# A change to a kernel

A Trainium2 kernel in raw Bass. Each change is traced through the code before it is run; then its result is given, and at the end why.

## The inputs

The reference program's inputs, by name, type and shape:

~~~text
r_dense_t: float32 [2048, 256]
ids: int32 [2048, 26]
tbl_0: float32 [12500, 64]
tbl_1: float32 [1250, 64]
tbl_2: float32 [125000, 64]
tbl_3: float32 [1000, 64]
tbl_4: float32 [1000, 64]
tbl_5: float32 [12500, 64]
tbl_6: float32 [1000, 64]
tbl_7: float32 [1250, 64]
tbl_8: float32 [12500, 64]
tbl_9: float32 [125000, 64]
tbl_10: float32 [1250, 64]
tbl_11: float32 [12500, 64]
tbl_12: float32 [1250, 64]
tbl_13: float32 [12500, 64]
tbl_14: float32 [1250, 64]
tbl_15: float32 [1250, 64]
tbl_16: float32 [1250, 64]
tbl_17: float32 [125000, 64]
tbl_18: float32 [1000, 64]
tbl_19: float32 [12500, 64]
tbl_20: float32 [1000, 64]
tbl_21: float32 [1000, 64]
tbl_22: float32 [12500, 64]
tbl_23: float32 [1250, 64]
tbl_24: float32 [12500, 64]
tbl_25: float32 [1250, 64]
W_top1: float32 [768, 512]
b_top1: float32 [512]
W_top2: float32 [512, 256]
b_top2: float32 [256]
W_top3: float32 [256, 1]
L0_rec_Wd: float32 [128, 256]
L0_rec_gd: float32 [128]
L0_rec_bd: float32 [128]
L0_rec_Ws: float32 [128, 64]
L0_rec_gs: float32 [128]
L0_rec_bs: float32 [128]
L0_rec_Wsi: float32 [32, 26]
L0_rec_gsi: float32 [32]
L0_rec_bsi: float32 [32]
L0_rec_Wl: float32 [512, 528]
L0_rec_gl: float32 [512]
L0_rec_bl: float32 [512]
~~~

## The kernel

This version passes the check below. Parts that the changes do not touch are left out, as marked.

~~~python
from contextlib import ExitStack
import numpy as np
import concourse.bass as bass
from concourse import mybir
F32 = mybir.dt.float32
F32R = mybir.dt.float32r
I32 = mybir.dt.int32
ALU = mybir.AluOpType
ACT = mybir.ActivationFunctionType
AX = mybir.AxisListType
P = 128
NF = 26
DS = 64
E = 128
PJ = 32
DD = 256
KOUT = 512
KUSE = 384
H1, H2 = 512, 256
EPS = 1e-5
BATCH = 2048
SUPERS = 4
ITERS = 4
SUPER = BATCH // SUPERS
GROUP = 64
TILES = GROUP * NF // P
CHUNKS = [(0, 4), (4, 7), (7, 10), (10, 13)]
STEPS = ITERS * len(CHUNKS)
BS = GROUP // 4
QC = PJ + 2
TW = 4 * PJ + 8
NG = PJ // 4
OFF = [sum(4 * (4 * h + 3) for h in range(g)) for g in range(NG + 1)]
XOFF, ROFF, SXOFF, ONEOFF = OFF[NG], OFF[NG] + PJ, OFF[NG] + 2 * PJ, OFF[NG] + 2 * PJ + 1
FCH = 5
FEAT = FCH * P
WINDOW = 6
BM = ONEOFF - 4 * P + 1
VECS, VN = {}, 0
for _name, _n in (("gs", 1), ("gd", 1), ("bd", 1), ("gr", 1), ("ga", FCH), ("gb", FCH), ("ba", FCH), ("bb", FCH),
                  ("gl", 3), ("bl", 3), ("b1", 4), ("b2", 2), ("w3", 2), ("rowmask", 4)):
    VECS[_name] = (VN, _n)
    VN += _n
def first_sample(i):
    return P * i // NF
def last_sample(i):
    return (P * i + P - 1) // NF
def u_pieces(k):
    out = []
    for i in range(TILES):
        a, b = max(first_sample(i), BS * k), min(last_sample(i) + 1, BS * (k + 1))
        if a < b:
            out.append((i, a, b))
    return out
def parts(name, last, each, slots):
    total, out, at = last * each, [], 0
    for i in range(len(slots)):
        end = total * (i + 1) // len(slots)
        items = []
        while at < end:
            k = at // each
            stop = min(end, (k + 1) * each)
            items.append((name, k, at - k * each, stop - k * each))
            at = stop
        out.append((slots[i], items))
    return out
SLOTS = [[] for _ in range(2 * STEPS)]
for _at, _items in ([(0, [("dense_turn", 0), ("dense_turn", 1)]), (1, [("dense_product", 0)]),
                     (2, [("x_sums", 0)]), (3, [("x_spread", 0)]),
                     (4, [("turn_gram", 0), ("turn_gram", 1)]), (5, [("turn_gram", 2), ("turn_gram", 3)]),
                     (6, [("turn_gram", 4), ("turn_gram", 5)]), (7, [("turn_gram", 6)]),
                     (8, [("turn_gram", 7), ("turn_gram", 8)]), (9, [("turn_gram", 9)]),
                     (10, [("turn_feat", 0), ("turn_feat", 1)]),
                     (11, [("turn_feat", 2), ("turn_feat", 3)]), (12, [("turn_feat", 4)])]
                    + parts("linear", 4, 15, range(13, 19))
                    + [(19, [("turn_dense", 0)]), (20, [("turn_dense", 1), ("turn_z", 0)]),
                       (21, [("turn_z", 1), ("turn_z", 2)])]
                    + parts("layer1", 4, 15, range(22, 28)) + parts("layer2", 2, 12, range(28, 31))
                    + [(31, [("layer3", 0), ("sum_x", 0)])]):
    SLOTS[_at] += _items
OF_THIS_SUPER = ("sum_x", "dense_turn", "dense_product", "x_sums", "x_spread", "move_early")
EARLY = 3
PRODUCTS = {"linear": 15, "layer1": 15, "layer2": 12}
def readers(late):
    slots = [[] for _ in range(2 * STEPS)]
    for at, items in enumerate(SLOTS):
        for name, k, *cut in items:
            for part, (stage, by) in late.items():
                if stage == name and (not cut or cut[1] == PRODUCTS[name]):
                    slots[at + by].append((part, k))
    return slots
def run_slot(stage, slots, at, s, b):
    for name, *args in slots[at]:
        if name == "sum_x" and b is None:
            continue
        of = s if name in OF_THIS_SUPER else b
        if of is not None:
            stage[name](of, *args)
def after(s, n, k=1):
    return not isinstance(s, int) or STEPS * s + n >= k
def back_to(s, n):
    if n >= 0:
        return (s, n) if not isinstance(s, int) or s < SUPERS else None
    if isinstance(s, int) and s == 0:
        return None
    return (s - 1, n + STEPS)
def build(nc, a, out):
    ctx = ExitStack()
    with ctx:
        def sb(name, shape, dt=F32):
            return ctx.enter_context(nc.sbuf_tensor(name, shape, dt))
        def psum(name, shape):
            return ctx.enter_context(nc.psum_tensor(name, shape, F32))
        def sem(name):
            return ctx.enter_context(nc.semaphore(name))
# ... lines 116 to 119 left out
        ps_b = [psum(f"ps_b{i}", [P, 512]) for i in range(2)]
        big = sb("big", [P, 3 * P + TILES * WINDOW])
        ident, center, blockmask = big[:, 0:P], big[:, P:2 * P], big[:, 2 * P:3 * P]
        window = big[:, 3 * P:].rearrange("p (i w) -> p i w", w=WINDOW)
        small = sb("small", [PJ, PJ + NF])
# ... lines 125 to 128 left out
        def vec(name):
            at, n = VECS[name]
            return vecs[:, at:at + n]
# ... lines 132 to 149 left out
        b1z = sb("b1z", [P, 4])
# ... lines 151 to 163 left out
        gram_all, gram_early = sb("gram_all", [P, PJ + 8, P]), sb("gram_early", [P, PJ + 8, 2, 4 * EARLY])
        dense = sb("dense", [P, 4, DD])
        d_hi, d_lo = sb("d_hi", [P, 2, 512], F32R), sb("d_lo", [P, 2, 512], F32R)
        xa, xb = sb("xa", [P, 512]), sb("xb", [P, 512])
        std_x, rstd_x = sb("std_x", [P, 4]), sb("rstd_x", [P, 4])
        xt = sb("xt", [P, 4, P])
        feat = sb("feat", [P, 4, FEAT])
        f_hi, f_lo = sb("f_hi", [P, FCH, 512], F32R), sb("f_lo", [P, FCH, 512], F32R)
        stats, mv = sb("stats", [P, 4, 6]), sb("mv", [P, 4, 2])
        std_o, rstd_o = sb("std_o", [P, 4]), sb("rstd_o", [P, 4])
        zn = sb("zn", [P, 4, KUSE])
        z_hi, z_lo = sb("z_hi", [P, 3, 512], F32R), sb("z_lo", [P, 3, 512], F32R)
        yrow = sb("yrow", [1, 512])
        shift_t = prod[:].rearrange("p w d -> p (w d)").rearrange("p (k e) -> p k e", k=4)
        w_raw = feat[:].rearrange("p j f -> p (j f)").rearrange("p (c m) -> p c m", c=5)
        zn_flat = zn[:].rearrange("p j k -> p (j k)")
        w2_raw = zn_flat[:, 0:4 * H2].rearrange("p (c m) -> p c m", c=4)
        bmat = zn_flat[:, 4 * H2:4 * H2 + FCH * BM].rearrange("p (c m) -> p c m", c=FCH)
        spread = scaled[0:NF].rearrange("p i g d -> p i (g d)")
        h1_hi, h1_lo = f_hi[:, 0:4, :], f_lo[:, 0:4, :]
        h2 = zn_flat[:, 0:2 * 512].rearrange("p (m b) -> p m b", m=2)
        h1f = [feat[:, m, 0:512] for m in range(4)]
        s_ids, s_dense, s_out = sem("ids_loaded"), sem("dense_loaded"), sem("out_stored")
        s_const, s_vecs, s_wl, s_w1, s_w2 = (sem("front_weights_loaded"), sem("vectors_loaded"), sem("wl_loaded"),
# ... lines 188 to 190 left out
        s_row = [[sem(f"rows_landed_{b}_{i}") for i in range(TILES)] for b in range(2)]
        pp, dp, pw, dw, s_chain = (sem("prep_pe"), sem("prep_dve"), sem("back_weights_pe"), sem("back_weights_dve"),
                                   sem("prep_chain"))
        s_tr, s_t, s_u, s_y, s_z = sem("embt_done"), sem("t_done"), sem("u_done"), sem("y_done"), sem("gram_done")
        s_dt, s_xp, s_xv, s_xs = sem("dense_turned"), sem("x_product"), sem("x_variance"), sem("rstd_x_spread")
        s_q, s_sx, s_ft, s_o = sem("gram_turned"), sem("sum_x_done"), sem("feat_turned"), sem("block_out")
        s_zt, s_et, s_h1, s_h2, s_yo = (sem("z_turned"), sem("dense_turned_again"), sem("h1_product"),
                                        sem("h2_product"), sem("y_product"))
        s_yfree = sem("y_row_free")
        a_tr, a_std, a_hi, a_sq, a_sdy, a_z = (sem("embt_copied"), sem("std_s_ready"), sem("u_high"), sem("y_squared"),
                                               sem("std_y_ready"), sem("gram_copied"))
        a_dh, a_xs, a_xd = sem("dense_high"), sem("x_squared"), sem("std_x_ready")
        a_f, a_fh, a_sdo, a_zn, a_zh, a_eh = (sem("feat_by_act"), sem("feat_high"), sem("std_o_ready"), sem("z_ready"),
                                              sem("z_high"), sem("dense_high_again"))
        a_h1, a_h2, a_yo = sem("h1_ready"), sem("h2_ready"), sem("y_row_ready")
        d_prod, d_var, d_rs, d_sc, d_lo_u = (sem("t_times_s"), sem("var_s_ready"), sem("rstd_s_ready"),
                                             sem("rows_scaled"), sem("u_low"))
        d_vy, d_ry, d_t, d_x = sem("var_y_ready"), sem("rstd_y_ready"), sem("tvec_ready"), sem("x_in_tvec")
        d_dl, d_xr, d_xr2, d_dg, d_xn, d_xt = (sem("dense_low"), sem("rstd_x_ready"), sem("rstd_x_copied"), sem("rstd_x_on_diagonal"),
                                        sem("x_normed"), sem("xt_ready"))
        d_early = sem("early_moved")
        d_f, d_fl, d_bn, d_ag, d_ro, d_zl, d_el = (sem("feat_by_dve"), sem("feat_low"), sem("stats_ready"),
                                                   sem("mean_var_ready"), sem("rstd_o_ready"), sem("z_low"),
                                                   sem("dense_low_again"))
        d_h1h, d_h1l = sem("h1_high"), sem("h1_low")
        block = ctx.enter_context(nc.Block())
        def own_block(b, j):
            return b[:, 256 * (j % 2):256 * (j % 2 + 1)].rearrange("t (c j p) -> t c j p", c=2, j=4)[:, :, j, :]
        def gram_place(n, g):
            it, k = divmod(n, 4)
            return 32 * it + 16 * g + 4 * k
        @block.sync
        def _(sp):
            sp.dma_start(ids[:], a["ids"]).then_inc(s_ids, 16)
            sp.dma_start(base[:], a["c_base"]).then_inc(s_ids, 16)
            sp.dma_start(big[:], a["c_big"]).then_inc(s_const, 16)
            sp.dma_start(wsd[:], a["Wsd"]).then_inc(s_const, 16)
# ... lines 228 to 231 left out
            def load_dense(s):
                sp.dma_start(dense[:], a["dense"][bass.ds(s * P, P), :, :]).then_inc(s_dense, 16)
            def store(b):
                sp.wait_ge(a_yo, b + 2)
                sp.dma_start(out[bass.ds(b, 1), :], yrow[0:1, :]).then_inc(s_out, 16)
                sp.wait_ge(s_out, 16 * b + 16)
                sp.sem_inc(s_yfree, 1)
# ... lines 239 to 281 left out
        def _(pe):
            def triple(dst, stationary, moving, first, last):
                (sh, sl), (mh, ml) = stationary, moving
                pe.matmul(dst, sh, mh, start=first, stop=False)
                pe.matmul(dst, sh, ml, start=False, stop=False)
                return pe.matmul(dst, sl, mh, start=False, stop=last)
# ... lines 288 to 300 left out
            def shift_rows():
                pe.wait_ge(dw, 1)
                for c in range(FCH):
                    mm = pe.matmul(ps_b[0][0:BM, :], bmat[:, c, :], w_raw[:, c, :], start=(c == 0), stop=(c == FCH - 1))
                mm.then_inc(pw, 1)
            def shift_layer1():
                pe.wait_ge(s_w1, 16)
                for m in range(4):
                    for c in range(3):
                        mm = pe.matmul(ps_b[1][:, m:m + 1], w_raw[:, c, m * P:(m + 1) * P], bl[:, c:c + 1],
                                       start=(c == 0), stop=(c == 2))
                mm.then_inc(pw, 1)
            def turn_rows(s, n):
                it, c = divmod(n, 4)
                i0, i1 = CHUNKS[c]
                if after(s, n):
                    pe.wait_ge(d_prod, s * STEPS + n)
                for i in range(i0, i1):
                    pe.wait_ge(s_row[it % 2][i], 64 * s + 32 * (it // 2 + 1))
                    mm = pe.transpose(ps_t[:, (i - i0) * P:(i - i0 + 1) * P],
                                      emb[it % 2][:, i, :, :].rearrange("p g d -> p (g d)"), ident)
                mm.then_inc(s_tr, 1)
            def times_gram(s, n):
                i0, i1 = CHUNKS[n % 4]
                pe.wait_ge(a_tr, s * STEPS + n + 1)
                for i in range(i1 - i0):
                    mm = pe.matmul(ps_t[:, i * P:(i + 1) * P], embt[:, i * P:(i + 1) * P], gram2[:],
                                   start=True, stop=True)
                mm.then_inc(s_t, 1)
# ... lines 330 to 343 left out
            def project(s, n, g):
                pe.wait_ge(a_hi, s * 2 * STEPS + 2 * n + g + 1)
                pe.wait_ge(d_lo_u, s * 2 * STEPS + 2 * n + g + 1)
                if after(s, n):
                    pe.wait_ge(d_t, s * 2 * STEPS + 2 * n + g - 1)
                pe.matmul(ps_y[g][:, :], wg_hi[:], upair[:, g, :], start=True, stop=False)
                pe.matmul(ps_y[g][:, :], wg_lo[:], ushift[:, g, :], start=False, stop=True).then_inc(s_y, 1)
            def gram_y(s, n, g):
                pe.wait_ge(d_x, s * STEPS + n + 1)
                pe.wait_ge(d_t, s * 2 * STEPS + 2 * n + g + 1)
                if after(s, n + g):
                    pe.wait_ge(a_z, s * 2 * STEPS + 2 * n + g)
                for t in range(4):
                    tv = tvec[:, n % 2, g, t, :]
                    mm = pe.matmul(ps_z[:, t // 2, (t % 2) * TW:(t % 2 + 1) * TW], tv[:, 0:4 * PJ], tv,
                                   start=True, stop=True)
                mm.then_inc(s_z, 1)
            def dense_turn(s, c):
                if c == 0:
                    pe.wait_ge(s_dense, 16 if isinstance(s, int) else 32 * s)
                if c == 0 and not isinstance(s, int):
                    pe.wait_ge(d_f, 6 * (s - 1) + 1)
                if c == 1 and not isinstance(s, int):
                    pe.wait_ge(a_yo, s)
                for j in range(4):
                    mm = pe.transpose(ps_b[1 - c][:, j * P:(j + 1) * P], dense[:, j, c * P:(c + 1) * P], ident)
                mm.then_inc(s_dt, 1)
            def dense_product(s, _):
                pe.wait_ge(d_dl, 2 * s + 2)
                for c in range(2):
                    mm = triple(ps_b[1][:, :], (wd_hi[:, c, :], wd_lo[:, c, :]), (d_hi[:, c, :], d_lo[:, c, :]),
                                c == 0, c == 1)
                mm.then_inc(s_xp, 1)
            def x_sums(s, _):
                pe.wait_ge(a_xs, s + 1)
                for j in range(4):
                    mm = pe.matmul(ps_b[0][:, j:j + 1], xa[:, j * P:(j + 1) * P], ones[:, 0:1], start=True, stop=True)
                mm.then_inc(s_xv, 1)
            def x_spread(s, _):
                pe.wait_ge(d_dg, s + 1)
                pe.matmul(ps_b[0][:, :], ones[:], xa[:], start=True, stop=True).then_inc(s_xs, 1)
            def sum_x(b, _):
                if not isinstance(b, int):
                    pe.wait_ge(a_h2, 2 * b)
                for j in range(4):
                    mm = pe.matmul(ps_b[1][:, j:j + 1], xt[:, j, :], ones[:, 0:1], start=True, stop=True)
                mm.then_inc(s_sx, 1)
            def turn_gram(b, q):
                if q == 0:
                    pe.wait_ge(a_z, 2 * STEPS * (b + 1))
                    pe.wait_ge(d_early, b + 1)
                    if isinstance(b, int):
                        pe.wait_ge(a_yo, b + 1)
                    else:
                        pe.wait_ge(d_xt, b + 2)
                elif q % 2:
                    pe.wait_ge(d_f, 6 * b + (q - 1) // 2 + 1)
                else:
                    pe.wait_ge(a_f, 5 * b + q // 2)
                for m in range(4):
                    mm = pe.transpose(ps_b[q % 2][:, m * P:(m + 1) * P], gram_all[:, 4 * q + m, :], ident)
                mm.then_inc(s_q, 1)
            def turn_feat(b, c):
                if c == 0:
                    pe.wait_ge(a_f, 5 * b + 5)
                    pe.wait_ge(d_f, 6 * b + 6)
                if c >= 2:
                    pe.wait_ge(d_fl, FCH * b + c - 1)
                for j in range(4):
                    mm = pe.transpose(ps_b[c % 2][:, j * P:(j + 1) * P], feat[:, j, c * P:(c + 1) * P], ident)
                mm.then_inc(s_ft, 1)
            def products(dst, count, first, last, operands, done):
                for at in range(first, last):
                    c, i = divmod(at, 3)
                    mm = pe.matmul(dst, *operands(c, i), start=(at == 0), stop=(at == count - 1))
                if last == count:
                    mm.then_inc(done, 1)
            def linear(b, j, first, last):
                if first == 0:
                    pe.wait_ge(d_fl, FCH * b + FCH)
                    if j >= 2:
                        pe.wait_ge(a_zn, 4 * b + j - 1)
                r = slice(j * P, (j + 1) * P)
                products(ps_b[1 - j % 2][:, :], 15, first, last,
                         lambda c, i: ((f_hi, f_hi, f_lo)[i][:, c, r], (wl_hi, wl_lo, wl_hi)[i][:, c, :]), s_o)
            def turn_dense(b, c):
                if c == 0:
                    pe.wait_ge(s_dense, 32 * b + 48 if not isinstance(b, int) else 32 * SUPERS)
                pe.wait_ge(a_zn, 4 * b + 3 + c)
                for j in range(4):
                    mm = pe.transpose(ps_b[1 - c][:, j * P:(j + 1) * P], dense[:, j, c * P:(c + 1) * P], ident)
                mm.then_inc(s_et, 1)
            def turn_z(b, c):
                if c < 2:
                    pe.wait_ge(d_el, 2 * b + c + 1)
                else:
                    pe.wait_ge(d_zl, 3 * b + 1)
                if c == 0:
                    pe.wait_ge(a_zn, 4 * b + 4)
                for j in range(4):
                    mm = pe.transpose(ps_b[1 - c % 2][:, j * P:(j + 1) * P], zn[:, j, c * P:(c + 1) * P], ident)
                mm.then_inc(s_zt, 1)
            def layer1(b, m, first, last):
                if first == 0:
                    if m == 0:
                        pe.wait_ge(d_zl, 3 * b + 2)
                    elif m == 1:
                        pe.wait_ge(d_zl, 3 * b + 3)
                    else:
                        pe.wait_ge(a_h1, 4 * b + m - 1)
                if first < 12 <= last - 1 or first == 12:
                    pe.wait_ge(d_zl, 3 * b + 3)
                r = slice(m * P, (m + 1) * P)
                products(ps_b[m % 2][:, :], 15, first, last,
                         lambda c, i: ((w1_hi, w1_hi, w1_lo)[i][:, (c + 3) % 5, r],
                                       (d_hi, d_lo, d_hi)[i][:, c, :] if c < 2 else (z_hi, z_lo, z_hi)[i][:, c - 2, :]),
                         s_h1)
            def layer2(b, m, first, last):
                if first == 0:
                    pe.wait_ge(a_h1, 4 * b + 3 + m)
                if m == 0:
                    pe.wait_ge(d_h1l, 4 * b + min(4, (last - 1) // 3 + 1))
                r = slice(m * P, (m + 1) * P)
                products(ps_b[m][:, :], 12, first, last,
                         lambda c, i: ((w2_hi, w2_hi, w2_lo)[i][:, c, r], (h1_hi, h1_lo, h1_hi)[i][:, c, :]), s_h2)
            def layer3(b, _):
                for m in range(2):
                    pe.wait_ge(a_h2, 2 * b + m + 1)
                    mm = pe.matmul(ps_b[0][0:1, :], w3[:, m:m + 1], h2[:, m, :], start=(m == 0), stop=(m == 1))
                mm.then_inc(s_yo, 1)
            stage = {"dense_turn": dense_turn, "dense_product": dense_product, "x_sums": x_sums, "x_spread": x_spread,
                     "sum_x": sum_x, "turn_gram": turn_gram, "turn_feat": turn_feat, "linear": linear,
                     "turn_z": turn_z, "turn_dense": turn_dense, "layer1": layer1, "layer2": layer2, "layer3": layer3}
            def steps(s, b, count=STEPS):
                front = s if not isinstance(s, int) or s < SUPERS else None
                for n in range(count):
                    now, last, older = back_to(s, n), back_to(s, n - 1), back_to(s, n - 2)
                    if now:
                        turn_rows(*now)
                    if last:
                        mix_features(*last)
                    run_slot(stage, SLOTS, 2 * n, front, b)
                    if now:
                        times_gram(*now)
                    if older:
                        gram_y(*older, 0)
                    if b is None and n == 3:
                        shift_rows()
                    if b is None and n == 10:
                        shift_layer1()
                    run_slot(stage, SLOTS, 2 * n + 1, front, b)
                    if last:
                        project(*last, 0)
                        project(*last, 1)
                    if older:
                        gram_y(*older, 1)
            steps(0, None)
            pe.wait_ge(dw, 3)
            sum_x(0, 0)
# ... lines 503 to 506 left out
        def _(act):
            def copy(dst, src, done=None):
                ins = nc.scalar.activation(dst, src, ACT.Copy)
                if done is not None:
                    ins.then_inc(done, 1)
            def copy_turned(s, n):
                i0, i1 = CHUNKS[n % 4]
                w = (i1 - i0) * P
                act.wait_ge(s_tr, s * STEPS + n + 1)
                nc.scalar.activation(embt[:, 0:w], ps_t[:, 0:w], ACT.Copy).then_inc(a_tr, 1)
            def root_s(s, n):
                i0, i1 = CHUNKS[n % 4]
                w = 2 * (i1 - i0)
                act.wait_ge(d_var, s * STEPS + n + 1)
                nc.scalar.activation(std_s[:, 0:w], var_s[:, 0:w], ACT.Sqrt, bias=eps[:, 0:1],
                                     scale=1.0 / E).then_inc(a_std, 1)
            def u_high(s, n, g):
                act.wait_ge(s_u, s * STEPS + n + 1)
                nc.scalar.activation(upair[0:DS, g, :], ps_u[DS * g:DS * g + DS, :], ACT.Copy)
                nc.scalar.activation(ushift[0:DS, g, :], ps_u[DS * g:DS * g + DS, :], ACT.Copy).then_inc(a_hi, 1)
            def square_y(s, n, g):
                act.wait_ge(s_y, s * 2 * STEPS + 2 * n + g + 1)
                if after(s, n):
                    act.wait_ge(d_vy, s * 2 * STEPS + 2 * n + g - 1)
                nc.scalar.activation(ysq[:, g, :], ps_y[g][:, :], ACT.Square).then_inc(a_sq, 1)
            def root_y(s, n, g):
                act.wait_ge(d_vy, s * 2 * STEPS + 2 * n + g + 1)
                nc.scalar.activation(std_y[:, g, :], var_y[:, g, :], ACT.Sqrt, bias=eps[:, 0:1],
                                     scale=1.0 / PJ).then_inc(a_sdy, 1)
            def copy_gram(s, n, g):
                act.wait_ge(s_z, s * 2 * STEPS + 2 * n + g + 1)
                if n == EARLY and g == 0 and not isinstance(s, int):
                    act.wait_ge(s_q, (NG + 2) * s)
                if n < EARLY:
                    dst = gram_early[:, :, g, 4 * n:4 * n + 4]
                else:
                    dst = gram_all[:, :, gram_place(n, g):gram_place(n, g) + 4]
                src = ps_z[:, :, 0:2 * TW].rearrange("p b (t q) -> p b t q", t=2)
                for j in range(4):
                    r = slice(32 * j, 32 * j + 32)
                    nc.scalar.activation(dst[r, 0:PJ, :].rearrange("p q (b t) -> p b t q", b=2),
                                         src[r, :, :, PJ * j:PJ * (j + 1)], ACT.Copy)
                nc.scalar.activation(dst[:, PJ:PJ + 8, :].rearrange("p q (b t) -> p b t q", b=2),
                                     src[:, :, :, 4 * PJ:TW], ACT.Copy).then_inc(a_z, 1)
            def dense_turn(s, c):
                act.wait_ge(s_dt, 2 * s + c + 1)
                nc.scalar.activation(d_hi[:, c, :], ps_b[1 - c][:, :], ACT.Copy).then_inc(a_dh, 1)
            def dense_product(s, _):
                act.wait_ge(s_xp, s + 1)
                nc.scalar.activation(xa[:], ps_b[1][:, :], ACT.Square).then_inc(a_xs, 1)
            def x_sums(s, _):
                act.wait_ge(s_xv, s + 1)
                nc.scalar.activation(std_x[:], ps_b[0][:, 0:4], ACT.Sqrt, bias=eps[:, 0:1], scale=1.0 / E).then_inc(a_xd, 1)
            def turn_gram(b, q):
                if q % 2:
                    return
                act.wait_ge(s_q, (NG + 2) * b + q + 1)
                src = ps_b[0]
                if q < NG:
                    w = 4 * q + 3
                    dst = feat[:, :, OFF[q]:OFF[q] + 4 * w].rearrange("t j (m p) -> t m j p", m=4)
                    last = nc.scalar.activation(dst, src[:, :].rearrange("t (m j p) -> t m j p", m=4, j=4)[:, :, :, 0:w],
                                                ACT.Copy)
                else:
                    for j in range(2):
                        last = nc.scalar.activation(feat[:, j, XOFF:XOFF + 2 * PJ].rearrange("t (c p) -> t c p", c=2),
                                                    own_block(src, j), ACT.Copy)
                last.then_inc(a_f, 1)
            def turn_feat(b, c):
                act.wait_ge(s_ft, FCH * b + c + 1)
                nc.scalar.activation(f_hi[:, c, :], ps_b[c % 2][:, :], ACT.Copy).then_inc(a_fh, 1)
            def linear_root(b, j):
                act.wait_ge(d_ag, 4 * b + j + 1)
                nc.scalar.activation(std_o[:, j:j + 1], mv[:, j, 1:2], ACT.Sqrt, bias=eps[:, 0:1]).then_inc(a_sdo, 1)
            def linear_out(b, j):
                act.wait_ge(d_ro, 4 * b + j + 1)
                nc.scalar.activation(zn[:, j, :], ps_b[1 - j % 2][:, 0:KUSE], ACT.Copy,
                                     scale=rstd_o[:, j:j + 1]).then_inc(a_zn, 1)
            def turn_z(b, c):
                act.wait_ge(s_zt, 3 * b + c + 1)
                nc.scalar.activation(z_hi[:, c, :], ps_b[1 - c % 2][:, :], ACT.Copy).then_inc(a_zh, 1)
            def turn_dense(b, c):
                act.wait_ge(s_et, 2 * b + c + 1)
                nc.scalar.activation(d_hi[:, c, :], ps_b[1 - c][:, :], ACT.Copy).then_inc(a_eh, 1)
            def layer1(b, m):
                act.wait_ge(s_h1, 4 * b + m + 1)
                nc.scalar.activation(h1f[m], ps_b[m % 2][:, :], ACT.Relu, bias=b1z[:, m:m + 1]).then_inc(a_h1, 1)
            def layer2(b, m):
                act.wait_ge(s_h2, 2 * b + m + 1)
                nc.scalar.activation(h2[:, m, :], ps_b[m][:, :], ACT.Relu, bias=b2[:, m:m + 1]).then_inc(a_h2, 1)
            def layer3(b, _):
                act.wait_ge(s_yo, b + 1)
                act.wait_ge(s_yfree, b + 1)
                nc.scalar.activation(yrow[0:1, :].rearrange("o (t j) -> o t j", j=4),
                                     ps_b[0][0:1, :].rearrange("o (j t) -> o t j", j=4), ACT.Copy).then_inc(a_yo, 1)
            slots = readers({"dense_turn": ("dense_turn", 0), "dense_product": ("dense_product", 0),
                             "x_sums": ("x_sums", 0), "turn_gram": ("turn_gram", 0), "turn_feat": ("turn_feat", 0),
                             "linear_root": ("linear", 1), "linear_out": ("linear", 2), "turn_z": ("turn_z", 0),
                             "turn_dense": ("turn_dense", 0), "layer1": ("layer1", 0), "layer2": ("layer2", 0),
                             "layer3": ("layer3", 0)})
            stage = {"dense_turn": dense_turn, "dense_product": dense_product, "x_sums": x_sums,
                     "turn_gram": turn_gram, "turn_feat": turn_feat, "linear_root": linear_root,
                     "linear_out": linear_out, "turn_z": turn_z,
                     "turn_dense": turn_dense, "layer1": layer1, "layer2": layer2, "layer3": layer3}
            def steps(s, b, count=STEPS):
                front = s if not isinstance(s, int) or s < SUPERS else None
                for n in range(count):
                    now, last, older = back_to(s, n), back_to(s, n - 1), back_to(s, n - 2)
                    if now:
                        copy_turned(*now)
                    if older:
                        root_y(*older, 1)
                    if last:
                        u_high(*last, 0)
                        u_high(*last, 1)
                    run_slot(stage, slots, 2 * n, front, b)
                    if older:
                        copy_gram(*older, 0)
                    if now:
                        root_s(*now)
                    run_slot(stage, slots, 2 * n + 1, front, b)
                    if last:
                        square_y(*last, 0)
                        square_y(*last, 1)
                        root_y(*last, 0)
                    if older:
                        copy_gram(*older, 1)
            act.sem_inc(a_yo, 1)
            act.sem_inc(s_yfree, 1)
            act.wait_ge(dp, 2)
            steps(0, None)
            with act.Fori(1, SUPERS) as s:
                steps(s, s - 1)
            steps(SUPERS, SUPERS - 1)
        @block.vector
        def _(dve):
            V = nc.vector
            chain = [0]
            def link(ins):
                chain[0] += 1
                ins.then_inc(s_chain, 1)
                dve.wait_ge(s_chain, chain[0])
            def pair(hi, lo, src):
                link(V.tensor_copy(hi, src))
                return V.tensor_tensor(lo, src, hi.bitcast(F32), ALU.subtract)
# ... lines 652 to 668 left out
            H = slice(DS, P)
# ... lines 670 to 713 left out
            def weights_layer1(c):
                if c == 0:
                    dve.wait_ge(pw, 2)
                    link(V.tensor_tensor(b1z[:], ps_b[1][:, 0:4], b1, ALU.add))
                if c < 3:
                    link(V.tensor_scalar(w_raw[:, c, :], w_raw[:, c, :], gl[:, c:c + 1], None, ALU.mult))
                link(pair(w1_hi[:, c, :], w1_lo[:, c, :], w_raw[:, c, :]))
            def weights_layer2():
                dve.wait_ge(s_w2, 16)
                link(pair(w2_hi[:], w2_lo[:], w2_raw))
                link(V.memset(feat[:, :, ONEOFF:FEAT], 0.0))
                V.memset(feat[:, :, ONEOFF:ONEOFF + 1], 1.0).then_inc(dw, 1)
            def u_low(s, n, g):
                dve.wait_ge(a_hi, s * 2 * STEPS + 2 * n + g + 1)
                V.tensor_tensor(upair[DS:P, g, :], ps_u[DS * g:DS * g + DS, :],
                                upair[0:DS, g, :].bitcast(F32), ALU.subtract).then_inc(d_lo_u, 1)
            def variance_s(s, n):
                it, c = divmod(n, 4)
                i0, i1 = CHUNKS[c]
                w = 2 * (i1 - i0)
                dve.wait_ge(s_t, s * STEPS + n + 1)
                V.tensor_tensor(prod[:, 0:w, :], ps_t[:, 0:w * DS].rearrange("p (w d) -> p w d", d=DS),
                                emb[it % 2][:, i0:i1, :, :].rearrange("p i g d -> p (i g) d"),
                                ALU.mult).then_inc(d_prod, 1)
                dve.wait_ge(d_prod, s * STEPS + n + 1)
                V.tensor_reduce(var_s[:, 0:w], prod[:, 0:w, :], AX.X, ALU.add).then_inc(d_var, 1)
            def scale_s(s, n):
                it, c = divmod(n, 4)
                i0, i1 = CHUNKS[c]
                w = 2 * (i1 - i0)
                dve.wait_ge(a_std, s * STEPS + n + 1)
                V.reciprocal(rstd_s[:, 0:w], std_s[:, 0:w]).then_inc(d_rs, 1)
                dve.wait_ge(d_rs, s * STEPS + n + 1)
                V.tensor_tensor(scaled[:, i0:i1, :, :].rearrange("p i g d -> p (i g) d"),
                                emb[it % 2][:, i0:i1, :, :].rearrange("p i g d -> p (i g) d"),
                                rstd_s[:, 0:w].unsqueeze(2).to_broadcast([P, w, DS]), ALU.mult).then_inc(d_sc, 1)
            def variance_y(s, n, g):
                dve.wait_ge(a_sq, s * 2 * STEPS + 2 * n + g + 1)
                V.tensor_reduce(var_y[:, g, :], ysq[:, g, :].rearrange("p (s q) -> p s q", q=PJ), AX.X,
                                ALU.add).then_inc(d_vy, 1)
            def norm_y(s, n, g):
                dve.wait_ge(a_sdy, s * 2 * STEPS + 2 * n + g + 1)
                V.reciprocal(rstd_y[:, g, :], std_y[:, g, :]).then_inc(d_ry, 1)
                dve.wait_ge(d_ry, s * 2 * STEPS + 2 * n + g + 1)
                V.tensor_tensor(tvec[:, n % 2, g, :, 0:4 * PJ].rearrange("p t (j q) -> p t j q", j=4),
                                ps_y[g][:, :].rearrange("p (t j q) -> p t j q", t=4, j=4),
                                rstd_y[:, g, :].rearrange("p (t j) -> p t j", t=4).unsqueeze(3).to_broadcast(
                                    [P, 4, 4, PJ]), ALU.mult).then_inc(d_t, 1)
            def x_column(s, n):
                if n == 0:
                    dve.wait_ge(d_xt, s + 1)
                if after(s, n, 2):
                    dve.wait_ge(s_z, s * 2 * STEPS + 2 * n - 2)
                for g in range(2):
                    t0 = gram_place(n, g)
                    last = V.tensor_copy(tvec[:, n % 2, g, :, 4 * PJ:TW:2],
                                         xt[:, :, t0:t0 + 4].rearrange("p j t -> p t j"))
                last.then_inc(d_x, 1)
            def dense_turn(s, c):
                dve.wait_ge(a_dh, 2 * s + c + 1)
                V.tensor_tensor(d_lo[:, c, :], ps_b[1 - c][:, :], d_hi[:, c, :].bitcast(F32),
                                ALU.subtract).then_inc(d_dl, 1)
            def x_sums(s, _):
                dve.wait_ge(a_xd, s + 1)
                V.reciprocal(rstd_x[:], std_x[:]).then_inc(d_xr, 1)
                dve.wait_ge(d_xr, s + 1)
                V.tensor_tensor(xa[:].rearrange("p (j t) -> p j t", j=4), ident.unsqueeze(1).to_broadcast([P, 4, P]),
                                rstd_x[:].unsqueeze(2).to_broadcast([P, 4, P]), ALU.mult).then_inc(d_dg, 1)
            def x_spread(s, _):
                dve.wait_ge(s_xs, s + 1)
                V.tensor_copy(xb[:], ps_b[0][:, :]).then_inc(d_xr2, 1)
                dve.wait_ge(d_xr2, s + 1)
                V.tensor_tensor(xb[:], ps_b[1][:, :], xb[:], ALU.mult).then_inc(d_xn, 1)
                dve.wait_ge(d_xn, s + 1)
                V.tensor_scalar(xt[:].rearrange("p j t -> p (j t)"), xb[:], gd[:, 0:1], bd[:, 0:1],
                                ALU.mult, ALU.add).then_inc(d_xt, 1)
            def move_early(s):
                if not isinstance(s, int):
                    dve.wait_ge(s_q, (NG + 2) * s)
                dve.wait_ge(a_z, 2 * STEPS * s + 2 * EARLY)
                V.tensor_copy(gram_all[:, :, 0:32].rearrange("p q (g t) -> p q g t", g=2)[:, :, :, 0:4 * EARLY],
                              gram_early[:]).then_inc(d_early, 1)
            def sum_x(b, _):
                dve.wait_ge(s_sx, b + 1)
                V.tensor_copy(feat[:, :, SXOFF:SXOFF + 1].rearrange("t j o -> t (j o)"), ps_b[1][:, 0:4]).then_inc(d_f, 1)
            def turn_gram(b, q):
                if q % 2 == 0:
                    return
                dve.wait_ge(s_q, (NG + 2) * b + q + 1)
                if q < NG:
                    w = 4 * q + 3
                    last = V.tensor_copy(feat[:, :, OFF[q]:OFF[q] + 4 * w].rearrange("t j (m p) -> t m j p", m=4),
                                         ps_b[1][:, :].rearrange("t (m j p) -> t m j p", m=4, j=4)[:, :, :, 0:w])
                else:
                    for j in range(2, 4):
                        last = V.tensor_copy(feat[:, j, XOFF:XOFF + 2 * PJ].rearrange("t (c p) -> t c p", c=2),
                                             own_block(ps_b[1], j))
                last.then_inc(d_f, 1)
            def turn_feat(b, c):
                dve.wait_ge(a_fh, FCH * b + c + 1)
                V.tensor_tensor(f_lo[:, c, :], ps_b[c % 2][:, :], f_hi[:, c, :].bitcast(F32),
                                ALU.subtract).then_inc(d_fl, 1)
            def linear(b, j):
                dve.wait_ge(s_o, 4 * b + j + 1)
                V.bn_stats(stats[:, j, :], ps_b[1 - j % 2][:, :]).then_inc(d_bn, 1)
                dve.wait_ge(d_bn, 4 * b + j + 1)
                dve.sem_inc(s_seen, 1)
                V.bn_aggr(mv[:, j, :], stats[:, j, :]).then_inc(d_ag, 1)
            def linear_rstd(b, j):
                dve.wait_ge(a_sdo, 4 * b + j + 1)
                V.reciprocal(rstd_o[:, j:j + 1], std_o[:, j:j + 1]).then_inc(d_ro, 1)
            def turn_z(b, c):
                dve.wait_ge(a_zh, 3 * b + c + 1)
                V.tensor_tensor(z_lo[:, c, :], ps_b[1 - c % 2][:, :], z_hi[:, c, :].bitcast(F32),
                                ALU.subtract).then_inc(d_zl, 1)
            def turn_dense(b, c):
                dve.wait_ge(a_eh, 2 * b + c + 1)
                V.tensor_tensor(d_lo[:, c, :], ps_b[1 - c][:, :], d_hi[:, c, :].bitcast(F32),
                                ALU.subtract).then_inc(d_el, 1)
            def layer1(b, m):
                dve.wait_ge(a_h1, 4 * b + m + 1)
                V.tensor_copy(h1_hi[:, m, :], h1f[m]).then_inc(d_h1h, 1)
                dve.wait_ge(d_h1h, 4 * b + m + 1)
                V.tensor_tensor(h1_lo[:, m, :], h1f[m], h1_hi[:, m, :].bitcast(F32), ALU.subtract).then_inc(d_h1l, 1)
            slots = readers({"dense_turn": ("dense_turn", 0), "x_sums": ("x_sums", 0), "x_spread": ("x_spread", 0),
                             "sum_x": ("sum_x", 0), "turn_gram": ("turn_gram", 0), "turn_feat": ("turn_feat", 0),
                             "linear": ("linear", 0), "linear_rstd": ("linear", 1), "turn_z": ("turn_z", 0),
                             "turn_dense": ("turn_dense", 0), "layer1": ("layer1", 1)})
            slots[10].insert(0, ("move_early",))
            stage = {"dense_turn": dense_turn, "x_sums": x_sums, "x_spread": x_spread, "move_early": move_early,
                     "sum_x": sum_x, "turn_gram": turn_gram, "turn_feat": turn_feat, "linear": linear,
                     "linear_rstd": linear_rstd, "turn_z": turn_z, "turn_dense": turn_dense, "layer1": layer1}
            def steps(s, b, count=STEPS):
                front = s if not isinstance(s, int) or s < SUPERS else None
                for n in range(count):
                    now, last = back_to(s, n), back_to(s, n - 1)
                    if last:
                        u_low(*last, 0)
                    if now:
                        variance_s(*now)
                    if last:
                        u_low(*last, 1)
                    run_slot(stage, slots, 2 * n, front, b)
                    if now:
                        scale_s(*now)
                    if last:
                        variance_y(*last, 0)
                        variance_y(*last, 1)
                    run_slot(stage, slots, 2 * n + 1, front, b)
                    if b is None:
                        if n == 2:
                            shift_matrix()
                        if 4 <= n <= 8:
                            weights_linear(n - 4)
                        if 11 <= n <= 15:
                            weights_layer1(n - 11)
                        if n == 15:
                            weights_layer2()
                    if last:
                        x_column(*last)
                        norm_y(*last, 0)
                        norm_y(*last, 1)
            steps(0, None)
            sum_x(0, 0)
            with dve.Fori(1, SUPERS) as s:
                steps(s, s - 1)
            steps(SUPERS, SUPERS - 1)
def split(link, V, tmp, dst, src, hi, lo, take_hi, take_lo):
    link(V.tensor_copy(dst, src))
    link(V.tensor_copy(hi, dst.bitcast(F32)))
    link(V.tensor_tensor(lo, src, hi, ALU.subtract))
    link(V.tensor_scalar(hi, hi, take_hi, None, ALU.mult))
    link(V.scalar_tensor_tensor(dst, lo, take_lo, hi, ALU.mult, ALU.add))
def constants():
    r = np.arange(P)
    c = {}
    row = P * np.arange(TILES)[None, :] + r[:, None]
    c["c_spread"] = (np.arange(NF)[:, None, None] == (row % NF).T[None])
    first = np.array([first_sample(i) for i in range(TILES)])
# ... lines 893 to 918 left out
def kernel(**inputs):
# ... lines 920 to 926 left out
    def place(v, where, none):
        full = np.full((FEAT,) + v.shape[1:], none, np.float32)
        full[where >= 0] = v[where[where >= 0]]
        return np.ascontiguousarray(full.reshape((FCH, P) + v.shape[1:]).swapaxes(0, 1))
    def cols(v, n):
        return np.ascontiguousarray(v.reshape(n, P).T)
# ... lines 933 to 960 left out
    for name, v in arrays.items():
        v = np.ascontiguousarray(v)
        feed[f"in_{name}"] = v
        a[name] = nc.dram_tensor(f"in_{name}", v.shape, mybir.dt.from_np(v.dtype), kind="ExternalInput").ap()
    out = nc.dram_tensor("out_y", (SUPERS, SUPER), F32, kind="ExternalOutput").ap()
# ... lines 966 to 969 left out
~~~

## The check

Each version is built for the chip and then run in the instruction-level simulator with its race detector on. The run must end, and the outputs must be finite and agree with the reference within bounds. A version can fail by a data race, a semaphore race, a deadlock, NaN or inf, wrong values, a read of memory that it has not written, or a refusal by the build. The simulator fills memory that was never written with NaN and refuses most reads of bytes that still belong to an earlier tile.

## Change 1, to the kernel above

~~~diff
--- before.py
+++ after.py
@@ -68,14 +68,13 @@
 for _at, _items in ([(0, [("dense_turn", 0), ("dense_turn", 1)]), (1, [("dense_product", 0)]),
                      (2, [("x_sums", 0)]), (3, [("x_spread", 0)]),
                      (4, [("turn_gram", 0), ("turn_gram", 1)]), (5, [("turn_gram", 2), ("turn_gram", 3)]),
-                     (6, [("turn_gram", 4), ("turn_gram", 5)]), (7, [("turn_gram", 6)]),
-                     (8, [("turn_gram", 7), ("turn_gram", 8)]), (9, [("turn_gram", 9)]),
-                     (10, [("turn_feat", 0), ("turn_feat", 1)]),
-                     (11, [("turn_feat", 2), ("turn_feat", 3)]), (12, [("turn_feat", 4)])]
-                    + parts("linear", 4, 15, range(13, 19))
-                    + [(19, [("turn_dense", 0)]), (20, [("turn_dense", 1), ("turn_z", 0)]),
-                       (21, [("turn_z", 1), ("turn_z", 2)])]
-                    + parts("layer1", 4, 15, range(22, 28)) + parts("layer2", 2, 12, range(28, 31))
+                     (6, [("turn_gram", 4), ("turn_gram", 5)]), (7, [("turn_gram", 6), ("turn_gram", 7)]),
+                     (8, [("turn_gram", 8), ("turn_gram", 9)]), (9, [("turn_dense", 0), ("turn_dense", 1)]),
+                     (10, [("turn_feat", 0), ("turn_feat", 1)]), (11, [("turn_feat", 2), ("turn_feat", 3)]),
+                     (12, [("turn_feat", 4)])]
+                    + parts("linear", 4, 15, range(12, 19))
+                    + [(20, [("turn_z", 0), ("turn_z", 1)]), (21, [("turn_z", 2)])]
+                    + parts("layer1", 4, 15, range(21, 29)) + parts("layer2", 2, 12, range(29, 31))
                     + [(31, [("layer3", 0), ("sum_x", 0)])]):
     SLOTS[_at] += _items
 OF_THIS_SUPER = ("sum_x", "dense_turn", "dense_product", "x_sums", "x_spread", "move_early")
@@ -200,7 +199,7 @@
         a_tr, a_std, a_hi, a_sq, a_sdy, a_z = (sem("embt_copied"), sem("std_s_ready"), sem("u_high"), sem("y_squared"),
                                                sem("std_y_ready"), sem("gram_copied"))
         a_dh, a_xs, a_xd = sem("dense_high"), sem("x_squared"), sem("std_x_ready")
-        a_f, a_fh, a_sdo, a_zn, a_zh, a_eh = (sem("feat_by_act"), sem("feat_high"), sem("std_o_ready"), sem("z_ready"),
+        a_f, a_fh, a_sdo, a_zh, a_eh = (sem("feat_by_act"), sem("feat_high"), sem("std_o_ready"),
                                               sem("z_high"), sem("dense_high_again"))
         a_h1, a_h2, a_yo = sem("h1_ready"), sem("h2_ready"), sem("y_row_ready")
         d_prod, d_var, d_rs, d_sc, d_lo_u = (sem("t_times_s"), sem("var_s_ready"), sem("rstd_s_ready"),
@@ -209,10 +208,10 @@
         d_dl, d_xr, d_xr2, d_dg, d_xn, d_xt = (sem("dense_low"), sem("rstd_x_ready"), sem("rstd_x_copied"), sem("rstd_x_on_diagonal"),
                                         sem("x_normed"), sem("xt_ready"))
         d_early = sem("early_moved")
-        d_f, d_fl, d_bn, d_ag, d_ro, d_zl, d_el = (sem("feat_by_dve"), sem("feat_low"), sem("stats_ready"),
+        d_f, d_fl, d_zn, d_bn, d_ag, d_ro, d_zl, d_el = (sem("feat_by_dve"), sem("feat_low"), sem("z_ready"), sem("stats_ready"),
                                                    sem("mean_var_ready"), sem("rstd_o_ready"), sem("z_low"),
                                                    sem("dense_low_again"))
-        d_h1h, d_h1l = sem("h1_high"), sem("h1_low")
+        d_h1l = sem("h1_low")
         block = ctx.enter_context(nc.Block())
         def own_block(b, j):
             return b[:, 256 * (j % 2):256 * (j % 2 + 1)].rearrange("t (c j p) -> t c j p", c=2, j=4)[:, :, j, :]
@@ -407,7 +406,9 @@
                 if c == 0:
                     pe.wait_ge(a_f, 5 * b + 5)
                     pe.wait_ge(d_f, 6 * b + 6)
-                if c >= 2:
+                if c < 2:
+                    pe.wait_ge(d_el, 2 * b + c + 1)
+                else:
                     pe.wait_ge(d_fl, FCH * b + c - 1)
                 for j in range(4):
                     mm = pe.transpose(ps_b[c % 2][:, j * P:(j + 1) * P], feat[:, j, c * P:(c + 1) * P], ident)
@@ -420,26 +421,32 @@
                     mm.then_inc(done, 1)
             def linear(b, j, first, last):
                 if first == 0:
+                    if j == 0:
+                        pe.wait_ge(d_fl, FCH * b + 4)
+                    elif j == 1:
+                        pe.wait_ge(d_fl, FCH * b + FCH)
+                    else:
+                        pe.wait_ge(d_zn, 4 * b + j - 1)
+                if first <= 12 < last:
                     pe.wait_ge(d_fl, FCH * b + FCH)
-                    if j >= 2:
-                        pe.wait_ge(a_zn, 4 * b + j - 1)
                 r = slice(j * P, (j + 1) * P)
                 products(ps_b[1 - j % 2][:, :], 15, first, last,
                          lambda c, i: ((f_hi, f_hi, f_lo)[i][:, c, r], (wl_hi, wl_lo, wl_hi)[i][:, c, :]), s_o)
             def turn_dense(b, c):
                 if c == 0:
                     pe.wait_ge(s_dense, 32 * b + 48 if not isinstance(b, int) else 32 * SUPERS)
-                pe.wait_ge(a_zn, 4 * b + 3 + c)
+                if c == 0:
+                    pe.wait_ge(a_f, 5 * b + 5)
+                else:
+                    pe.wait_ge(d_f, 6 * b + 6)
                 for j in range(4):
-                    mm = pe.transpose(ps_b[1 - c][:, j * P:(j + 1) * P], dense[:, j, c * P:(c + 1) * P], ident)
+                    mm = pe.transpose(ps_b[c][:, j * P:(j + 1) * P], dense[:, j, c * P:(c + 1) * P], ident)
                 mm.then_inc(s_et, 1)
             def turn_z(b, c):
-                if c < 2:
-                    pe.wait_ge(d_el, 2 * b + c + 1)
-                else:
+                if c == 0:
+                    pe.wait_ge(d_zn, 4 * b + 4)
+                if c == 2:
                     pe.wait_ge(d_zl, 3 * b + 1)
-                if c == 0:
-                    pe.wait_ge(a_zn, 4 * b + 4)
                 for j in range(4):
                     mm = pe.transpose(ps_b[1 - c % 2][:, j * P:(j + 1) * P], zn[:, j, c * P:(c + 1) * P], ident)
                 mm.then_inc(s_zt, 1)
@@ -451,7 +458,7 @@
                         pe.wait_ge(d_zl, 3 * b + 3)
                     else:
                         pe.wait_ge(a_h1, 4 * b + m - 1)
-                if first < 12 <= last - 1 or first == 12:
+                if first <= 12 < last:
                     pe.wait_ge(d_zl, 3 * b + 3)
                 r = slice(m * P, (m + 1) * P)
                 products(ps_b[m % 2][:, :], 15, first, last,
@@ -578,18 +585,15 @@
             def linear_root(b, j):
                 act.wait_ge(d_ag, 4 * b + j + 1)
                 nc.scalar.activation(std_o[:, j:j + 1], mv[:, j, 1:2], ACT.Sqrt, bias=eps[:, 0:1]).then_inc(a_sdo, 1)
-            def linear_out(b, j):
-                act.wait_ge(d_ro, 4 * b + j + 1)
-                nc.scalar.activation(zn[:, j, :], ps_b[1 - j % 2][:, 0:KUSE], ACT.Copy,
-                                     scale=rstd_o[:, j:j + 1]).then_inc(a_zn, 1)
             def turn_z(b, c):
                 act.wait_ge(s_zt, 3 * b + c + 1)
                 nc.scalar.activation(z_hi[:, c, :], ps_b[1 - c % 2][:, :], ACT.Copy).then_inc(a_zh, 1)
             def turn_dense(b, c):
                 act.wait_ge(s_et, 2 * b + c + 1)
-                nc.scalar.activation(d_hi[:, c, :], ps_b[1 - c][:, :], ACT.Copy).then_inc(a_eh, 1)
+                nc.scalar.activation(d_hi[:, c, :], ps_b[c][:, :], ACT.Copy).then_inc(a_eh, 1)
             def layer1(b, m):
                 act.wait_ge(s_h1, 4 * b + m + 1)
+                nc.scalar.activation(h1_hi[:, m, :], ps_b[m % 2][:, :], ACT.Relu, bias=b1z[:, m:m + 1])
                 nc.scalar.activation(h1f[m], ps_b[m % 2][:, :], ACT.Relu, bias=b1z[:, m:m + 1]).then_inc(a_h1, 1)
             def layer2(b, m):
                 act.wait_ge(s_h2, 2 * b + m + 1)
@@ -601,12 +605,12 @@
                                      ps_b[0][0:1, :].rearrange("o (j t) -> o t j", j=4), ACT.Copy).then_inc(a_yo, 1)
             slots = readers({"dense_turn": ("dense_turn", 0), "dense_product": ("dense_product", 0),
                              "x_sums": ("x_sums", 0), "turn_gram": ("turn_gram", 0), "turn_feat": ("turn_feat", 0),
-                             "linear_root": ("linear", 1), "linear_out": ("linear", 2), "turn_z": ("turn_z", 0),
+                             "linear_root": ("linear", 1), "turn_z": ("turn_z", 0),
                              "turn_dense": ("turn_dense", 0), "layer1": ("layer1", 0), "layer2": ("layer2", 0),
                              "layer3": ("layer3", 0)})
             stage = {"dense_turn": dense_turn, "dense_product": dense_product, "x_sums": x_sums,
                      "turn_gram": turn_gram, "turn_feat": turn_feat, "linear_root": linear_root,
-                     "linear_out": linear_out, "turn_z": turn_z,
+                     "turn_z": turn_z,
                      "turn_dense": turn_dense, "layer1": layer1, "layer2": layer2, "layer3": layer3}
             def steps(s, b, count=STEPS):
                 front = s if not isinstance(s, int) or s < SUPERS else None
@@ -819,30 +823,31 @@
                 dve.wait_ge(d_bn, 4 * b + j + 1)
                 dve.sem_inc(s_seen, 1)
                 V.bn_aggr(mv[:, j, :], stats[:, j, :]).then_inc(d_ag, 1)
-            def linear_rstd(b, j):
+            def linear_out(b, j):
                 dve.wait_ge(a_sdo, 4 * b + j + 1)
                 V.reciprocal(rstd_o[:, j:j + 1], std_o[:, j:j + 1]).then_inc(d_ro, 1)
+                dve.wait_ge(d_ro, 4 * b + j + 1)
+                V.tensor_scalar(zn[:, j, :], ps_b[1 - j % 2][:, 0:KUSE], rstd_o[:, j:j + 1], None,
+                                ALU.mult).then_inc(d_zn, 1)
             def turn_z(b, c):
                 dve.wait_ge(a_zh, 3 * b + c + 1)
                 V.tensor_tensor(z_lo[:, c, :], ps_b[1 - c % 2][:, :], z_hi[:, c, :].bitcast(F32),
                                 ALU.subtract).then_inc(d_zl, 1)
             def turn_dense(b, c):
                 dve.wait_ge(a_eh, 2 * b + c + 1)
-                V.tensor_tensor(d_lo[:, c, :], ps_b[1 - c][:, :], d_hi[:, c, :].bitcast(F32),
+                V.tensor_tensor(d_lo[:, c, :], ps_b[c][:, :], d_hi[:, c, :].bitcast(F32),
                                 ALU.subtract).then_inc(d_el, 1)
             def layer1(b, m):
                 dve.wait_ge(a_h1, 4 * b + m + 1)
-                V.tensor_copy(h1_hi[:, m, :], h1f[m]).then_inc(d_h1h, 1)
-                dve.wait_ge(d_h1h, 4 * b + m + 1)
                 V.tensor_tensor(h1_lo[:, m, :], h1f[m], h1_hi[:, m, :].bitcast(F32), ALU.subtract).then_inc(d_h1l, 1)
             slots = readers({"dense_turn": ("dense_turn", 0), "x_sums": ("x_sums", 0), "x_spread": ("x_spread", 0),
                              "sum_x": ("sum_x", 0), "turn_gram": ("turn_gram", 0), "turn_feat": ("turn_feat", 0),
-                             "linear": ("linear", 0), "linear_rstd": ("linear", 1), "turn_z": ("turn_z", 0),
+                             "linear": ("linear", 0), "linear_out": ("linear", 1), "turn_z": ("turn_z", 0),
                              "turn_dense": ("turn_dense", 0), "layer1": ("layer1", 1)})
             slots[10].insert(0, ("move_early",))
             stage = {"dense_turn": dense_turn, "x_sums": x_sums, "x_spread": x_spread, "move_early": move_early,
                      "sum_x": sum_x, "turn_gram": turn_gram, "turn_feat": turn_feat, "linear": linear,
-                     "linear_rstd": linear_rstd, "turn_z": turn_z, "turn_dense": turn_dense, "layer1": layer1}
+                     "linear_out": linear_out, "turn_z": turn_z, "turn_dense": turn_dense, "layer1": layer1}
             def steps(s, b, count=STEPS):
                 front = s if not isinstance(s, int) or s < SUPERS else None
                 for n in range(count):
~~~

### Trace

1. Hunks in order.
- SLOTS: turn_gram is packed into slots 4–8, turn_dense moves to 9, linear spans 12–18, turn_z is at 20–21, layer1 spans 21–28, layer2 spans 29–30.
- Semaphores: `a_zn` and `d_h1h` go, `d_zn` comes.
- PE turn_feat: c<2 waits `d_el`.
- PE linear: `d_fl` and `d_zn` waits, banks ps_b[1 - j % 2].
- PE turn_dense: bank ps_b[c], waits `a_f`/`d_f`. PE turn_z: waits `d_zn`, `d_zl`.
- PE layer1: condition for the third `d_zl`.
- ACT: linear_out removed, turn_dense reads ps_b[c], layer1 also writes h1_hi.
- DVE: linear_out writes zn, turn_dense reads ps_b[c], layer1 keeps only the subtraction.

2. Names. The ACT tuple has five targets and five sems; the DVE tuple has eight and eight. No printed line still uses `a_zn`, `d_h1h` or `linear_rstd`. The tuples unpack cleanly.

3. Slots by hand. linear has 60 products over 7 slots, with ends 8, 17, 25, 34, 42, 51, 60. So j=0 ends in slot 13, j=1 in 15, j=2 in 17, j=3 in 18. layer1 has 60 over 8 slots, with ends 7, 15, 22, 30, 37, 45, 52, 60 at slots 21..28. So m=0 ends in 22, m=1 in 24, m=2 in 26, m=3 in 28. layer2 has 24 over 2 slots: slot 29 holds `(0, 0, 12)` and slot 30 holds `(1, 0, 12)`.

4. turn_gram and turn_dense banks. q=7 in slot 7 waits `d_f` 6b+4, which is q=5's read; q=9 waits 6b+5, which is q=7's. turn_dense c=0 writes ps_b[0] after `a_f` 5b+5, and q=8 was the fifth ACT reader. c=1 writes ps_b[1] after `d_f` 6b+6, after q=9. Readers use the same `ps_b[c]`. The `s_dense` wait depends on loads in the left-out sync lines; nothing is assumed about them.

5. Does the earlier turn_dense overwrite d_hi while it is needed? dense_product reads it in slot 1, before turn_dense on the PE; ACT overwrites only after `s_et`. Per the Trainium skill's TensorE page, matmuls complete in program order, so that read is over. d_lo is written after `a_eh`. The next dense_turn follows layer1 on the PE. Closed.

6. turn_feat and linear banks. c=0 and c=1 wait `d_el` 2b+1 and 2b+2, the DVE reads of the two banks. linear j=0 takes ps_b[1] after `d_fl` 5b+4 (c=3). Its slot-12 piece covers at=0..7, so c≤2; the next piece has `8 <= 12 < 15` and waits 5b+5. j=1 takes ps_b[0] after 5b+5, which is c=4's read. j=2 waits `d_zn` 4b+1, j=3 waits 4b+2. All match the bank's previous reader.

7. DVE linear_out: `V.tensor_scalar(zn[:, j, :], ps_b[1 - j % 2][:, 0:KUSE], rstd_o[:, j:j + 1], None, ALU.mult)` has one PSUM input and a [P,1] scalar, which is legal. It waits `d_ro` for its own reciprocal. zn shares bytes with h2, but layer3 of the earlier block precedes `s_o` on the PE. turn_z c=0 waits `d_zn` 4b+4, which covers j=2 and j=3 and so both banks; c=1 needs no more. Closed.

8. layer1 operands. m=0 in slot 21 (at 0..6) waits `d_zl` 3b+2: ps_b[0] is free and z chunk 0 is ready. The slot-22 piece, 7..15, waits 3b+3 before at=12. ACT then writes h1_hi without an increment and h1f with `a_h1`. The skill's PSUM page gives ScalarE a strict FIFO, and the second instruction's increment follows the first. The f_hi bytes under h1_hi were last read by linear, which is before `s_h1`. Closed.

9. Can each PE wait be met, given where the DVE does the work? The PE's step n runs: turn_rows, mix_features, slot 2n, times_gram(n), gram_y, slot 2n+1, then `project(*last, 0)` and `project(*last, 1)`. The DVE's step n runs: u_low, variance_s(n), slot 2n, scale_s, `variance_y(*last, 0)`, `variance_y(*last, 1)`, slot 2n+1. variance_y waits `a_sq`; ACT's square_y waits `s_y`, incremented by project(n-1) in PE step n. Hence DVE slot 2n+1 lies behind PE project, which lies behind PE slot 2n+1. A PE wait in an odd slot must not need DVE work of the same slot. Similarly, DVE slot 2n lies behind times_gram(n), which follows PE slot 2n.

10. Applying that rule:
- Slot 9: `d_f` 6b+6 comes from DVE slot 8.
- Slot 10: `d_el` comes from slot 9.
- Slot 12: `d_fl` 5b+4 comes from slot 11.
- Slot 13: 5b+5 comes from slot 12.
- Slot 15: `d_zn` 4b+1 comes from linear_out in slot 14 (by=1 after 13).
- Slot 17: 4b+2 comes from slot 16.
- Slot 20: 4b+4 comes from slot 19.
- Slot 21: `d_zl` 3b+1 and 3b+2 come from slot 20.
- Slot 22: 3b+3 comes from slot 21.

All are at least one slot earlier.

11. Slot 29. PE `layer2(b, 0, 0, 12)` executes `pe.wait_ge(d_h1l, 4 * b + min(4, (last - 1) // 3 + 1))`; with last=12, 11 // 3 + 1 = 4, so it waits 4b+4. The fourth increment is DVE layer1(b, 3). It is placed by `"layer1": ("layer1", 1)` one slot after m=3's final piece: 28 + 1 = 29. That is the same slot, and it is odd.

12. First trip: s=1, b=0, n=14. The PE is stopped in slot 29 with `d_h1l` at 3, needing 4. The DVE in step 14 passes variance_s(14) and scale_s(14), since times_gram(14) and gram_y(12, 0) were issued before PE slot 29. It then reaches variance_y(1, 13, 0), which needs `a_sq` 32 + 26 + 1 = 59. ACT's square_y(1, 13, 0) needs `s_y` 59, raised by project(1, 13, 0), which stands after slot 29 on the PE. Could an earlier project have raised it? Step 13's last projection was (1, 12, 1), giving 32 + 24 + 2 = 58. So PE waits on DVE, DVE on ACT, ACT on PE.

13. Did the old schedule avoid this? There layer1 ended in slot 27, so m=3's low part was in DVE slot 28. Slot 28's layer2 piece had last=8 and needed only 4b+3, with m=2 done in DVE slot 27; slot 29 then needed 4b+4 from slot 28. The new packing removed that one-slot lead.

14. Weighing. Banks, operands and buffer reuse hold in the printed lines. The cycle of step 12 depends only on program order and is met in the first loop trip on every schedule, before any output row of block 0 is stored. The forecast is a hang at PE slot 29.

Verdict before the run: it deadlocks (chance of passing: 3 in 100).

### Result

The version deadlocked.

~~~text
DeadlockException: Deadlock detected!
simulate(): machine quiescent with 39 timeline(s) still parked — deadlock:
  core 0 I-2349: parked on SemWait { wait: SyncWait { sync_type: semaphore, id: 202, ant_name: Some("h1_low"), wait_mode: sem_ge_reg, wait_value: None, wait_reg: Some("PE_tmp_2047") }, receive_overhead_ns: 29 }
  core 0 I-326: parked on SemWait { wait: SyncWait { sync_type: semaphore, id: 181, ant_name: Some("rows_scaled"), wait_mode: sem_ge_reg, wait_value: None, wait_reg: Some("Pool_tmp_323") }, receive_overhead_ns: 8 }
  core 0 I-3945: parked on SemWait { wait: SyncWait { sync_type: semaphore, id: 158, ant_name: Some("h2_product"), wait_mode: sem_ge_reg, wait_value: None, wait_reg: Some("Activation_tmp_3487") }, receive_overhead_ns: 8 }
  core 0 I-5379: parked on SemWait { wait: Sync
~~~

## Trying a fix

Step 11, with step 12's cycle: I-2349 is the PE parked on "h1_low" (`d_h1l`), and "h2_product" is parked behind it; the message is cut before the rest. Layer1 must end by slot 27, so layer2 can start in 28 needing only 4b+3.

~~~diff
--- before.py
+++ after.py
@@ -75,5 +75,5 @@
                     + parts("linear", 4, 15, range(12, 19))
                     + [(20, [("turn_z", 0), ("turn_z", 1)]), (21, [("turn_z", 2)])]
-                    + parts("layer1", 4, 15, range(21, 29)) + parts("layer2", 2, 12, range(29, 31))
+                    + parts("layer1", 4, 15, range(21, 28)) + parts("layer2", 2, 12, range(28, 31))
                     + [(31, [("layer3", 0), ("sum_x", 0)])]):
     SLOTS[_at] += _items
~~~

Layer1 pieces end at 8, 17, 25, 34, 42, 51, 60, so the products finish in slots 22, 24, 26, 27. Their low parts come in DVE slots 23, 25, 27, 28. Layer2 needs 4b+3 in slot 28 and 4b+4 in slot 29, each one slot later. The `d_zl` and `a_h1` waits keep a lead too. Later trips and the left-out sync lines remain unproven, a small risk. Chance of passing: 90 in 100.

The patched version passed the check.

The run confirms that ending layer1 in slot 27, with layer2 in slots 28 to 30, cures the deadlock in the simulator; the patched version was not run on a chip. It gives up the change's eight-slot layer1 and two-slot layer2 and keeps the rest. "Layer1 must end by slot 27" is too strong: the DVE reader's one-slot delay in `"layer1": ("layer1", 1)` is another place to mend. With a delay of 0 the fourth increment would fall in DVE slot 28, which does not depend on PE work after the wait in slot 29.

## Why change 1 failed

The rule comes from the code: each engine issues in its own order and blocks at a wait, so an increment that another engine places behind the waiting engine's later work cannot arrive. Before the change, layer1's earlier end kept the delayed DVE reader one slot ahead of the PE's wait. A chip would hang too, since these waits are in the program (not run).

The trace in hindsight. The forecast was right. Steps 11 and 12 decided it, and the counts 59 and 58 recount correctly.

Step 12's chain is real, but ACT is also stopped earlier: its slot 29 `layer2` reader waits `s_h2` ahead of `square_y`, which agrees with the parked `h2_product`.

Step 4 left the `s_dense` loads open because the lines are left out; the pass of the patched version, which keeps that wait, settles it for the simulator.

To carry over. When stages are repacked into slots, recompute for each wait in which slot its increment now falls, slot delays included, and whether the engine that raises it must first get past a wait on work that the waiting engine issues only later.
